# A change to a kernel

A Trainium2 kernel in raw Bass. Each change is traced through the code before it is run; then its result is given, and at the end why.

## The inputs

From the reference program:

~~~python
kernel_name = 'mk_adaln_attn_ffn_d1_seqx_r8_e214e0'
~~~

The reference program's inputs, by name, type and shape:

~~~text
x: float32 [8, 128, 512]
itok_B_0_7: int32 [8]
itok_B_0_23: int32 [8]
L0_cond_W: float32 [512, 512]
L0_cond_Wr: float32 [8, 512]
L0_cond_A: float32 [8, 16, 512]
L0_cond_B: float32 [8, 512, 16]
L0_attn_up_w: float32 [128, 512]
L0_attn_gate_w: float32 [128, 512]
L0_attn_local_point: float32 [128]
L0_attn_local_approx_output: float32 [512, 128]
L0_attn_fuse_weight: float32 [512, 128, 6]
L0_attn_discount_factor: float32 [6]
L0_attn_ffn_gate_w: float32 [1248, 512]
L0_attn_ffn_up_w: float32 [1248, 512]
L0_attn_ffn_down_w: float32 [512, 1248]
L0_cond2_W: float32 [512, 512]
L0_cond2_b: float32 [512]
L0_cond2_lora_As: float32 [32, 512, 16]
L0_cond2_lora_Bs: float32 [32, 16, 512]
L0_ffn_w1: float32 [1376, 512]
L0_ffn_w3: float32 [1376, 512]
L0_ffn_w2: float32 [512, 1376]
L0_ffn_lora_A1: float32 [16, 512]
L0_ffn_lora_B1: float32 [1376, 16]
L0_ffn_lora_A3: float32 [16, 512]
L0_ffn_lora_B3: float32 [1376, 16]
L0_ffn_lora_A2: float32 [16, 1376]
L0_ffn_lora_B2: float32 [512, 16]
~~~

## The kernel

This version passes the check below. Parts that the changes do not touch are left out, as marked.

~~~python
from contextlib import ExitStack
import concourse.bass as bass
from concourse import mybir
ALU = mybir.AluOpType
ACT = mybir.ActivationFunctionType
AX = mybir.AxisListType
F32 = mybir.dt.float32
F32R = mybir.dt.float32r
I32 = mybir.dt.int32
P = 128
BATCH, SEQ, D = 8, 128, 512
TOKENS = BATCH * SEQ
HALVES = 2
N = TOKENS // HALVES
TILES = N // P
KC = D // P
EXPERTS, RANK = 8, 16
SLOTS = 32
ORDERS = 6
THD = 2.5
F1, F2 = 1248, 1376
C1, C2 = -(-F1 // P), -(-F2 // P)
SCALING = 2.0
LANG_BIAS = 5.0
BIG = 3.0e38
P_CA = 0
P_CW = 1
P_CB = P_CW + KC
P_UP = P_CB + 1
P_GATE = P_UP + 1
P_AP = P_GATE + 1
P_F1 = P_AP + 1 + ORDERS
P_D1 = P_F1 + 2 * C1
P_W2 = P_D1 + C1
P_F2 = P_W2 + KC
P_D2 = P_F2 + 2 * C2
PIECES = P_D2 + C2
RING = 4
KS = 96
LO_A = slice(64, 96)
LO_B = slice(32, 64)
S_WR = 0
S_LP = S_WR + KC * EXPERTS
S_B2 = S_LP + 1
S_DISC = S_B2 + KC
S_REV = S_DISC + ORDERS
S_IOTA = S_REV + EXPERTS
S_MASK = S_IOTA + EXPERTS
S_ID = S_MASK + BATCH
S_COLS = S_ID + P
def build(nc, x, ids_b, slot_ids, small, pieces, lora_a, lora_b, stk13, stk2, stk_up, out):
    with ExitStack() as ctx:
        def sb(name, shape, dt=F32):
            return ctx.enter_context(nc.sbuf_tensor(name, shape, dt))
        def sem(name):
            return ctx.enter_context(nc.semaphore(name))
        X = sb("X", [P, HALVES, KC, N])
        H = sb("H", [P, HALVES, KC, 2, N], F32R)
        G = sb("G", [P, HALVES, 11, 2, N], F32R)
        WU = sb("WU", [P, 4, 2, N], F32R)
        raw = sb("raw", [P, RING, N])
        T = sb("T", [P, 8, N])
        ga_raw = sb("ga_raw", [P, BATCH * KC * RANK])
        gb_raw = sb("gb_raw", [P, D])
        sm = sb("sm", [P, S_COLS])
        idb = sb("idb", [P, BATCH], I32)
        idf = sb("idf", [P, BATCH])
        slot_i = sb("slot_i", [1, BATCH], I32)
        slot_f = sb("slot_f", [1, 3, BATCH])
        slot_ok = sb("slot_ok", [1, BATCH], I32)
        coef = sb("coef", [P, ORDERS])
        lang = sb("lang", [P, BATCH, EXPERTS])
        S13 = sb("S13", [KS, 2, D], F32R)
        S2 = sb("S2", [KS, C2 * P + D], F32R)
        SU = sb("SU", [KS, 2, 2, P], F32R)
        su_raw = sb("su_raw", [KS, 2, 2, P])
        lg = sb("lg", [P, 2, TILES, EXPERTS])
        lg2 = sb("lg2", [P, 2, TILES, EXPERTS])
        eq = sb("eq", [P, 4, TILES, EXPERTS])
        one1 = sb("one1", [P, 2, TILES, EXPERTS])
        one2 = sb("one2", [P, 2, TILES, EXPERTS])
        col = sb("col", [P, 2, 8, TILES])
        PB = [ctx.enter_context(nc.psum_tensor(f"pb{i}", [P, N], F32)) for i in range(8)]
        XS = 7
        CW = [G[:, 1, k] for k in range(KC)]
        CA, CB, UPW, GATEW = G[:, 1, 4], G[:, 0, 0], G[:, 1, 5], G[:, 1, 6]
        GATED = [G[:, 0, 1], G[:, 0, 2]]
        APW = [WU[:, m] for m in range(4)] + [G[:, 0, XS + m] for m in range(3)]
        W2 = [G[:, 0, k] for k in range(KC)]
        A2S, B2S = G[:, 0, 4], G[:, 0, 5]
        MASKED = [G[:, 1, 0], G[:, 1, 1]]
        DOWN1 = [WU[:, j] for j in range(4)] + [H[:, j // KC, j % KC] for j in range(C1 - 4)]
        DOWN2 = [WU[:, (j + 2) % 4] for j in range(4)] + [H[:, j // KC, j % KC] for j in range(C2 - 4)]
        LOGITS, LOWB, GATEST = (6, 5), (1, 6), (0, 7)
        BASE1 = ((2, 3, 7, 4), (0, 1, 2, 3))
        UPB, GATEB = (4, 6), (5, 7)
        APB = ((0, 1, 2, 3), (4, 5, 6, 7))
        PAIR = ((0, 1), (2, 3))
        DOWNB = ((4, 5, 6, 7), (0, 1, 2, 3))
        LOW2B = (4, 1)
        BASE2 = ((5, 6, 7, 0), (2, 3, 4, 5))
        MERGE = (6, 7)
        x_in = [[sem(f"x_in{h}{c}") for c in range(KC)] for h in range(HALVES)]
        small_in = sem("small_in")
        ids_in = sem("ids_in")
        slots_in = sem("slots_in")
        raw_in = [sem(f"raw_in{s}") for s in range(RING)]
        lora_a_in, lora_b_in = sem("lora_a_in"), sem("lora_b_in")
        stk_in = sem("stk_in")
        su_in = [sem("su_in0"), sem("su_in1")]
        out_done = sem("out_done")
        logits_done = sem("logits_done")
        low_done = sem("low_done")
        gates_t_done = sem("gates_t_done")
        base_done = sem("base_done")
        upgate_done = sem("upgate_done")
        order_done = sem("order_done")
        approx_done = sem("approx_done")
        f1_done, f2_done = sem("f1_done"), sem("f2_done")
        down1_done, down2_done = sem("down1_done"), sem("down2_done")
        merge_done = sem("merge_done")
        hi_w = sem("hi_w")
        hi_x = sem("hi_x")
        hi_low = sem("hi_low")
        hi_base = sem("hi_base")
        hi_term = sem("hi_term")
        hi_g1, hi_g2 = sem("hi_g1"), sem("hi_g2")
        silu1, silu2 = sem("silu1"), sem("silu2")
        hi_x1 = sem("hi_x1")
        hi_lora = sem("hi_lora")
        hi_stk = sem("hi_stk")
        hi_su = sem("hi_su")
        coef_done = sem("coef_done")
        exp_done = sem("exp_done")
        gates_copied = sem("gates_copied")
        abs_done = sem("abs_done")
        lang_done = sem("lang_done")
        slots_ok = sem("slots_ok")
        w_ready = sem("w_ready")
        x_ready = sem("x_ready")
        low_mul = sem("low_mul")
        low_ready = sem("low_ready")
        base_ready = sem("base_ready")
        logits_read = sem("logits_read")
        gap_done = sem("gap_done")
        gates_done = sem("gates_done")
        delta_done = sem("delta_done")
        term_mul = sem("term_mul")
        term_ready = sem("term_ready")
# ... lines 150 to 160 left out
        def f32(ap):
            return ap.bitcast(F32)
        def raw_slot(p):
            return raw[:, p % RING, :]
        def raw_count(p):
            return 16 * (p // RING + 1)
        def term_count(h, m):
            return 2 * (m - 1) + h + 1
        block = ctx.enter_context(nc.Block())
        @block.sync
        def _(sp):
            for c in range(KC):
                sp.dma_start(X[:, 0, c, :], x[0, c]).then_inc(x_in[0][c], 16)
                if c < RING:
                    sp.dma_start(raw_slot(c), pieces[c]).then_inc(raw_in[c], 16)
            whole = (PIECES - RING) // RING
            with sp.Fori(0, whole) as i:
                for s in range(RING):
                    sp.wait_ge(w_ready, i * RING + s + 1)
                    sp.dma_start(raw[:, s, :], pieces[i * RING + RING + s]).then_inc(raw_in[s], 16)
            for p in range(RING * (whole + 1), PIECES):
                sp.wait_ge(w_ready, p - RING + 1)
                sp.dma_start(raw_slot(p), pieces[p]).then_inc(raw_in[p % RING], 16)
            for h in range(HALVES):
                for c in range(KC):
                    sp.wait_ge(out_ready, KC * h + c + 1)
                    sp.dma_start(out[h, c], X[:, h, c, :]).then_inc(out_done, 16)
            sp.wait_ge(out_done, 16 * HALVES * KC)
        @block.gpsimd
        def _(pool):
            pool.dma_start(slot_i[:], slot_ids).then_inc(slots_in, 16)
            pool.wait_ge(slots_ok, 1)
            for b in range(BATCH):
                s = pool.value_load(slot_ok[0:1, b:b + 1], min_val=0, max_val=SLOTS - 1)
                pool.dma_start(ga_raw[:, b * KC * RANK:(b + 1) * KC * RANK], lora_a[s]).then_inc(lora_a_in, 16)
                pool.dma_start(gb_raw[b * RANK:(b + 1) * RANK, :], lora_b[s]).then_inc(lora_b_in, 16)
            for c in range(2):
                pool.dma_start(su_raw[:, c], stk_up[c]).then_inc(su_in[c], 16)
            pool.wait_ge(term_ready, 2 * (ORDERS + 1))
            pool.dma_start(T[0:KS, 4:6, :], stk13).then_inc(stk_in, 16)
            pool.wait_ge(stk_ready, 1)
            pool.dma_start(T[0:KS, 4:8, :].rearrange("p a n -> p (a n)")[:, 0:C2 * P + D], stk2).then_inc(stk_in, 16)
            for c in range(2, C2):
                pool.wait_ge(su_ready, c - 1)
                pool.dma_start(su_raw[:, c % 2], stk_up[c]).then_inc(su_in[c % 2], 16)
        @block.scalar
        def _(act):
            act.dma_start(sm[:], small).then_inc(small_in, 16)
            act.dma_start(idb[:], ids_b).then_inc(ids_in, 16)
            for c in range(KC):
                act.dma_start(X[:, 1, c, :], x[1, c]).then_inc(x_in[1][c], 16)
            def copy(o, i):
                return nc.scalar.activation(o, i, ACT.Copy)
            def x_hi(h, c):
                act.wait_ge(x_in[h][c], 16)
                copy(G[:, h, XS + c, 0, :], X[:, h, c, :]).then_inc(hi_x, 1)
            def w_hi(p, dst):
                act.wait_ge(raw_in[p % RING], raw_count(p))
                copy(dst[:, 0, :], raw_slot(p)).then_inc(hi_w, 1)
            def gate_weights(h):
                act.wait_ge(gap_done, h + 1)
                nc.scalar.activation(col[:, h, 5, :], col[:, h, 4, :], ACT.Exp).then_inc(exp_done, 1)
            def gate_low(h):
                act.wait_ge(gates_t_done, h + 1)
                if h == 1:
                    act.wait_ge(low_mul, 1)
                copy(T[:, 1, :], PB[GATEST[h]][:]).then_inc(gates_copied, 1)
                act.wait_ge(low_mul, h + 1)
                copy(GATED[h][:, 0, :], T[:, 2 + h, :]).then_inc(hi_low, 1)
            def base_hi(h, c):
                act.wait_ge(base_done, KC * h + c + 1)
                copy(H[:, h, c, 0, :], PB[BASE1[h][c]][:]).then_inc(hi_base, 1)
            x_hi(0, 0)
            w_hi(P_CA, CA)
            for c in range(1, KC):
                x_hi(0, c)
            w_hi(P_CW, CW[0])
            gate_weights(0)
            for k in range(1, KC):
                w_hi(P_CW + k, CW[k])
            w_hi(P_CB, CB)
            act.wait_ge(small_in, 16)
            nc.scalar.activation(coef[:], sm[:, S_DISC:S_DISC + ORDERS], ACT.Exp, scale=-1.0).then_inc(coef_done, 1)
            for c in range(KC):
                x_hi(1, c)
            gate_low(0)
            w_hi(P_UP, UPW)
            w_hi(P_GATE, GATEW)
            for c in range(KC):
                base_hi(0, c)
            gate_weights(1)
            act.wait_ge(coef_done, 1)
            for m in range(ORDERS + 1):
                p = P_AP + m
                act.wait_ge(raw_in[p % RING], raw_count(p))
                if m >= 4:
                    act.wait_ge(base_done, KC)
                scale = coef[:, m - 1:m] if m else 1.0
                nc.scalar.activation(APW[m][:, 0, :], raw_slot(p), ACT.Copy, scale=scale).then_inc(hi_w, 1)
            gate_low(1)
            for c in range(KC):
                base_hi(1, c)
            def term_hi(h, m):
                if m == 0:
                    act.wait_ge(upgate_done, 2 * h + 1)
                    src = PB[UPB[h]][:]
                else:
                    act.wait_ge(term_mul, term_count(h, m))
                    src = T[:, 4 + 2 * h + m % 2, :]
                copy(G[:, h, m, 0, :], src).then_inc(hi_term, 1)
            for h in range(HALVES):
                term_hi(h, 0)
                act.wait_ge(delta_done, 2 * h + 1)
                nc.scalar.activation(T[:, 2 + h, :], T[:, h, :], ACT.Abs).then_inc(abs_done, 1)
                term_hi(h, 1)
            for m in range(2, ORDERS + 1):
                for h in range(HALVES):
                    term_hi(h, m)
            def ffn_unit(c, h, done, silu, g_mul, hi_g, first):
                act.wait_ge(done, 4 * c + 2 * h + 1)
                if not first:
                    act.wait_ge(g_mul, 2 * c + h - 1)
                nc.scalar.activation(T[:, h, :], PB[PAIR[h][0]][:], ACT.Silu).then_inc(silu, 1)
                act.wait_ge(g_mul, 2 * c + h + 1)
                copy(G[:, h, c, 0, :] if isinstance(c, int) else G[:, h, bass.ds(c, 1), 0, :],
                     T[:, 2 + h, :]).then_inc(hi_g, 1)
            for c in range(2):
                for k in range(2):
                    act.wait_ge(order_done, 2 * c + k + 1)
                    w_hi(P_F1 + 2 * c + k, WU[:, 2 * c + k])
            def ffn1_body(c, par, count):
                for h in range(HALVES):
                    ffn_unit(c, h, f1_done, silu1, g_mul1, hi_g1, False if not isinstance(c, int) else c == 0)
                act.wait_ge(f1_done, 4 * c + 4)
                for k in range(2):
                    s, n = count(k)
                    act.wait_ge(raw_in[s], n)
                    copy(WU[:, 2 * par + k, 0, :], raw[:, s, :]).then_inc(hi_w, 1)
            def static_count(p0):
                return lambda k: ((p0 + k) % RING, raw_count(p0 + k))
# ... lines 301 to 309 left out
            act.wait_ge(stk_in, 16)
            copy(S13[:], T[0:KS, 4:6, :]).then_inc(hi_stk, 1)
            act.wait_ge(stk_in, 32)
            stk_flat = T[0:KS, 4:8, :].rearrange("p a n -> p (a n)")[:, 0:C2 * P + D]
            copy(S2[:], stk_flat).then_inc(hi_stk, 1)
            def x1_hi(h):
                act.wait_ge(down1_done, KC * (h + 1))
                for c in range(KC):
                    act.wait_ge(x1_done, KC * h + c + 1)
                    copy(G[:, h, XS + c, 0, :], X[:, h, c, :]).then_inc(hi_x1, 1)
# ... lines 320 to 328 left out
            def su_hi(c, s):
                if s is None:
                    s = c % 2
                act.wait_ge(su_in[s], 16 * (c // 2 + 1) if isinstance(c, int) else c)
                copy(SU[:, s], su_raw[:, s]).then_inc(hi_su, 1)
            for c in range(2):
                su_hi(c, c)
            def low_hi(h):
                act.wait_ge(low_mul, HALVES + h + 1)
                copy(MASKED[h][:, 0, :], T[:, h, :]).then_inc(hi_low, 1)
            def base2_hi(h, c):
                act.wait_ge(base_done, KC * (HALVES + h) + c + 1)
                nc.scalar.activation(H[:, h, c, 0, :], PB[BASE2[h][c]][:], ACT.Identity,
                                     bias=sm[:, S_B2 + c:S_B2 + c + 1]).then_inc(hi_base, 1)
            def merged_hi(c, k):
                p = P_F2 + 2 * c + k
                act.wait_ge(merged, 2 * c + k + 1)
                copy(WU[:, 2 * c + k, 0, :], raw_slot(p)).then_inc(hi_w, 1)
# ... lines 347 to 355 left out
            def ffn2_body(c, par, su_n, raw_k, first):
                if su_n is not None:
                    act.wait_ge(su_in[par], su_n)
                    act.wait_ge(merge_done, 2 * c + 2)
                    copy(SU[:, par], su_raw[:, par]).then_inc(hi_su, 1)
                for h in range(HALVES):
                    ffn_unit(c, h, f2_done, silu2, g_mul2, hi_g2, first)
                act.wait_ge(f2_done, 4 * c + 4)
                for k in range(2):
                    act.wait_ge(merged, 2 * c + 4 + k + 1)
                    copy(WU[:, 2 * par + k, 0, :], raw[:, raw_k(k), :]).then_inc(hi_w, 1)
            def ring2(par):
                return lambda k: (P_F2 + 2 * (par + 2) + k) % RING
# ... lines 369 to 375 left out
            for j in range(4, C2):
                act.wait_ge(merged, 2 * C2 + j + 1)
                copy(DOWN2[j][:, 0, :], raw_slot(P_D2 + j)).then_inc(hi_w, 1)
        @block.vector
        def _(dve):
            steps = [0]
            def step(ins):
                steps[0] += 1
                ins.then_inc(dve_step, 1)
                dve.wait_ge(dve_step, steps[0])
            V = nc.vector
            def lo(dst, full, hi):
                return V.tensor_tensor(dst, full, f32(hi), ALU.subtract)
            def x_lo(h, c):
                dve.wait_ge(hi_x, KC * h + c + 1)
                lo(G[:, h, XS + c, 1, :], X[:, h, c, :], G[:, h, XS + c, 0, :]).then_inc(x_ready, 1)
            def w_lo(p, dst):
                dve.wait_ge(hi_w, p + 1)
                lo(dst[:, 1, :], raw_slot(p), dst[:, 0, :]).then_inc(w_ready, 1)
            def small_col(a, n=1):
                return sm[:, a:a + n]
            full4 = [P, TILES, EXPERTS]
            def over_e(ap):
                return ap.unsqueeze(2).to_broadcast(full4)
            rev = small_col(S_REV, EXPERTS).unsqueeze(1).to_broadcast(full4)
            def first_max(h, logits, m, k, one):
                step(V.tensor_reduce(col[:, h, m, :], logits, AX.X, ALU.max))
                step(V.tensor_tensor(eq[:, 2 * h, :, :], logits, over_e(col[:, h, m, :]), ALU.is_equal))
                step(V.tensor_tensor(eq[:, 2 * h + 1, :, :], eq[:, 2 * h, :, :], rev, ALU.mult))
                step(V.tensor_reduce(col[:, h, k, :], eq[:, 2 * h + 1, :, :], AX.X, ALU.max))
                step(V.tensor_tensor(one, rev, over_e(col[:, h, k, :]), ALU.is_equal))
            def route(h):
                dve.wait_ge(logits_done, h + 1)
                ps = PB[LOGITS[h]][:, 0:TILES * EXPERTS].rearrange("p (t e) -> p t e", t=TILES)
                V.scalar_tensor_tensor(lg[:, h], lang[:, TILES * h:TILES * (h + 1), :], LANG_BIAS, ps,
                                       ALU.mult, ALU.add).then_inc(logits_read, 1)
                dve.wait_ge(logits_read, h + 1)
                first_max(h, lg[:, h], 0, 1, one1[:, h])
                step(V.scalar_tensor_tensor(lg2[:, h], one1[:, h], -BIG, lg[:, h], ALU.mult, ALU.add))
                first_max(h, lg2[:, h], 2, 3, one2[:, h])
                V.tensor_tensor(col[:, h, 4, :], col[:, h, 2, :], col[:, h, 0, :], ALU.subtract).then_inc(gap_done, 1)
            def gates(h):
                dve.wait_ge(exp_done, h + 1)
                step(V.tensor_scalar(col[:, h, 6, :], col[:, h, 5, :], 1.0, 1.0 / SCALING, ALU.add, ALU.mult))
                step(V.reciprocal(col[:, h, 6, :], col[:, h, 6, :]))
                step(V.tensor_tensor(col[:, h, 7, :], col[:, h, 5, :], col[:, h, 6, :], ALU.mult))
                step(V.tensor_tensor(one1[:, h], one1[:, h], over_e(col[:, h, 6, :]), ALU.mult))
                step(V.tensor_tensor(one2[:, h], one2[:, h], over_e(col[:, h, 7, :]), ALU.mult))
                step(V.tensor_tensor(one1[:, h], one1[:, h], one2[:, h], ALU.add))
                if h == 1:
                    dve.wait_ge(gates_t_done, 1)
                V.tensor_copy(T[:, 0, :].rearrange("p (a r) -> p a r", r=RANK),
                              one1[:, h].rearrange("p t e -> p (t e)").unsqueeze(2)
                              .to_broadcast([P, TILES * EXPERTS, RANK])).then_inc(gates_done, 1)
            def gate_low(h):
                dve.wait_ge(low_done, h + 1)
                dve.wait_ge(gates_copied, h + 1)
                V.tensor_tensor(T[:, 2 + h, :], PB[LOWB[h]][:], T[:, 1, :], ALU.mult).then_inc(low_mul, 1)
                dve.wait_ge(hi_low, h + 1)
                lo(GATED[h][:, 1, :], T[:, 2 + h, :], GATED[h][:, 0, :]).then_inc(low_ready, 1)
            def base_lo(h, c):
                dve.wait_ge(hi_base, KC * h + c + 1)
                lo(H[:, h, c, 1, :], PB[BASE1[h][c]][:], H[:, h, c, 0, :]).then_inc(base_ready, 1)
            x_lo(0, 0)
            w_lo(P_CA, CA)
            dve.wait_ge(small_in, 16)
            dve.wait_ge(ids_in, 16)
            step(V.tensor_copy(idf[:], idb[:]))
            V.tensor_tensor(lang[:], sm[:, S_IOTA:S_IOTA + EXPERTS].unsqueeze(1).to_broadcast([P, BATCH, EXPERTS]),
                            idf[:].unsqueeze(2).to_broadcast([P, BATCH, EXPERTS]), ALU.is_equal).then_inc(lang_done, 1)
            dve.wait_ge(lang_done, 1)
            for c in range(1, KC):
                x_lo(0, c)
            w_lo(P_CW, CW[0])
            route(0)
            for k in range(1, KC):
                w_lo(P_CW + k, CW[k])
            w_lo(P_CB, CB)
            gates(0)
            for c in range(KC):
                x_lo(1, c)
            gate_low(0)
            dve.wait_ge(slots_in, 16)
            step(V.tensor_copy(slot_f[:, 0, :], slot_i[:]))
            step(V.tensor_scalar(slot_f[:, 1, :], slot_f[:, 0, :], 0.0, float(SLOTS), ALU.is_lt, ALU.mult))
            step(V.tensor_tensor(slot_f[:, 2, :], slot_f[:, 0, :], slot_f[:, 1, :], ALU.add))
            V.tensor_scalar(slot_ok[:], slot_f[:, 2, :], 0.0, SLOTS - 1.0, ALU.max, ALU.min).then_inc(slots_ok, 1)
            w_lo(P_UP, UPW)
            w_lo(P_GATE, GATEW)
            for c in range(KC):
                base_lo(0, c)
            route(1)
            gates(1)
            dve.wait_ge(coef_done, 1)
            for m in range(ORDERS + 1):
                p = P_AP + m
                dve.wait_ge(hi_w, p + 1)
                if m == 0:
                    lo(APW[m][:, 1, :], raw_slot(p), APW[m][:, 0, :]).then_inc(w_ready, 1)
                else:
                    V.scalar_tensor_tensor(APW[m][:, 1, :], raw_slot(p), coef[:, m - 1:m], f32(APW[m][:, 0, :]),
                                           ALU.mult, ALU.subtract).then_inc(w_ready, 1)
            gate_low(1)
            for c in range(KC):
                base_lo(1, c)
            def term(h, m):
                q = T[:, 4 + 2 * h + m % 2, :]
                if m == 1:
                    a, b = PB[UPB[h]][:], T[:, h, :]
                else:
                    a, b = T[:, 4 + 2 * h + (m - 1) % 2, :], T[:, 2 + h if m == 5 else h, :]
                    dve.wait_ge(term_mul, term_count(h, m - 1))
                V.tensor_tensor(q, a, b, ALU.mult).then_inc(term_mul, 1)
            lows = [0]
            def term_lo(h, m):
                lows[0] += 1
                dve.wait_ge(hi_term, lows[0])
                src = T[:, 4 + 2 * h + m % 2, :] if m else PB[UPB[h]][:]
                lo(G[:, h, m, 1, :], src, G[:, h, m, 0, :]).then_inc(term_ready, 1)
            for h in range(HALVES):
                term_lo(h, 0)
                dve.wait_ge(upgate_done, 2 * h + 2)
                V.tensor_scalar(T[:, h, :], PB[GATEB[h]][:], small_col(S_LP), None, ALU.subtract).then_inc(delta_done, 1)
                dve.wait_ge(delta_done, 2 * h + 1)
                term(h, 1)
                dve.wait_ge(abs_done, h + 1)
                V.scalar_tensor_tensor(T[:, 2 + h, :], T[:, 2 + h, :], THD, T[:, h, :], ALU.is_le,
                                       ALU.mult).then_inc(delta_done, 1)
                term_lo(h, 1)
            for m in range(2, ORDERS + 1):
                for h in range(HALVES):
                    if m == 5:
                        dve.wait_ge(delta_done, 2 * h + 2)
                    term(h, m)
                for h in range(HALVES):
                    term_lo(h, m)
# ... lines 512 to 514 left out
            for h in range(HALVES):
                for c in range(KC):
                    dve.wait_ge(approx_done, KC * h + c + 1)
                    V.tensor_tensor(X[:, h, c, :], PB[APB[h][c]][:], X[:, h, c, :], ALU.add).then_inc(res_added, 1)
            def ffn_unit(c, h, done, silu, g_mul, hi_g, g_ready):
                dve.wait_ge(done, 4 * c + 2 * h + 2)
                dve.wait_ge(silu, 2 * c + h + 1)
                V.tensor_tensor(T[:, 2 + h, :], PB[PAIR[h][1]][:], T[:, h, :], ALU.mult).then_inc(g_mul, 1)
                dve.wait_ge(hi_g, 2 * c + h + 1)
                g = G[:, h, c, :, :] if isinstance(c, int) else G[:, h, bass.ds(c, 1), :, :].rearrange("p a b n -> p (a b) n")
                lo(g[:, 1, :], T[:, 2 + h, :], g[:, 0, :]).then_inc(g_ready, 1)
            def split_up(n0, par, slot):
                for k in range(2):
                    dve.wait_ge(hi_w, n0 + k)
                    lo(WU[:, 2 * par + k, 1, :], raw[:, slot(k), :], WU[:, 2 * par + k, 0, :]).then_inc(w_ready, 1)
            def ffn1_body(c, par):
                for h in range(HALVES):
                    ffn_unit(c, h, f1_done, silu1, g_mul1, hi_g1, g_ready1)
                split_up(2 * c + (P_F1 + 4 + 1), par, lambda k: (P_F1 + 2 * (par + 2) + k) % RING)
# ... lines 534 to 548 left out
            def x1(h):
                for c in range(KC):
                    dve.wait_ge(down1_done, KC * h + c + 1)
                    dve.wait_ge(res_added, KC * h + c + 1)
                    V.tensor_tensor(X[:, h, c, :], PB[DOWNB[h][c]][:], X[:, h, c, :], ALU.add).then_inc(x1_done, 1)
                for c in range(KC):
                    dve.wait_ge(hi_x1, KC * h + c + 1)
                    lo(G[:, h, XS + c, 1, :], X[:, h, c, :], G[:, h, XS + c, 0, :]).then_inc(x1_ready, 1)
# ... lines 557 to 566 left out
            def su_lo(s, n):
                dve.wait_ge(hi_su, n)
                V.tensor_tensor(SU[LO_B, s], su_raw[LO_B, s], f32(SU[LO_B, s]), ALU.subtract).then_inc(su_ready, 1)
            for c in range(2):
                su_lo(c, c + 1)
            def mask_low(h):
                dve.wait_ge(low_done, HALVES + h + 1)
                mask = sm[:, S_MASK + TILES * h:S_MASK + TILES * (h + 1)].unsqueeze(2).to_broadcast([P, TILES, P])
                V.scalar_tensor_tensor(T[:, h, :].rearrange("p (t n) -> p t n", t=TILES),
                                       PB[LOW2B[h]][:].rearrange("p (t n) -> p t n", t=TILES), SCALING, mask,
                                       ALU.mult, ALU.mult).then_inc(low_mul, 1)
                dve.wait_ge(hi_low, HALVES + h + 1)
                lo(MASKED[h][:, 1, :], T[:, h, :], MASKED[h][:, 0, :]).then_inc(low_ready, 1)
            def base2_lo(h, c):
                dve.wait_ge(hi_base, KC * (HALVES + h) + c + 1)
                V.scalar_tensor_tensor(H[:, h, c, 1, :], PB[BASE2[h][c]][:], small_col(S_B2 + c), f32(H[:, h, c, 0, :]),
                                       ALU.add, ALU.subtract).then_inc(base_ready, 1)
            def merge(bank, dst, n):
                dve.wait_ge(merge_done, n)
                V.scalar_tensor_tensor(dst, PB[bank][:], SCALING, dst, ALU.mult, ALU.add).then_inc(merged, 1)
            def merge_up(c):
                for k in range(2):
                    p = P_F2 + 2 * c + k
                    dve.wait_ge(raw_in[p % RING], raw_count(p))
                    merge(MERGE[k], raw_slot(p), 2 * c + k + 1)
                for k in range(2):
                    w_lo(P_F2 + 2 * c + k, WU[:, 2 * c + k])
# ... lines 594 to 601 left out
            def ffn2_body(c, par, su, count):
                if su:
                    su_lo(par, c + 3)
                ffn_unit(c, 0, f2_done, silu2, g_mul2, hi_g2, g_ready2)
                for k in range(2):
                    s, n = count(k)
                    dve.wait_ge(raw_in[s], n)
                    merge(MERGE[k], raw[:, s, :], 2 * c + 4 + k + 1)
                ffn_unit(c, 1, f2_done, silu2, g_mul2, hi_g2, g_ready2)
                split_up(2 * c + (P_F2 + 4 + 1), par, lambda k: count(k)[0])
            def static_count(p0):
                return lambda k: ((p0 + k) % RING, raw_count(p0 + k))
# ... lines 614 to 626 left out
            for h in range(HALVES):
                for c in range(KC):
                    dve.wait_ge(down2_done, KC * h + c + 1)
                    dve.wait_ge(x1_done, KC * h + c + 1)
                    V.tensor_tensor(X[:, h, c, :], PB[DOWNB[h][c]][:], X[:, h, c, :], ALU.add).then_inc(out_ready, 1)
        @block.tensor
        def _(pe):
            def product(o, w, xx, cols, start, stop):
                pe.matmul(o, w[:, 1, cols], xx[:, 0, :], start=start, stop=False)
                pe.matmul(o, w[:, 0, cols], xx[:, 1, :], start=False, stop=False)
                return pe.matmul(o, w[:, 0, cols], xx[:, 0, :], start=False, stop=stop)
            def chunk(k):
                return slice(k * P, (k + 1) * P)
            def logits(h):
                pe.wait_ge(small_in, 16)
                for c in range(KC):
                    pe.wait_ge(x_in[h][c], 16)
                for t in range(TILES):
                    for k in range(KC):
                        mm = pe.matmul(PB[LOGITS[h]][:, t * EXPERTS:(t + 1) * EXPERTS], X[:, h, k, chunk(t)],
                                       sm[:, S_WR + k * EXPERTS:S_WR + (k + 1) * EXPERTS],
                                       start=(k == 0), stop=(k == KC - 1))
                mm.then_inc(logits_done, 1)
            def low_rank(h, w, bank, ready, n):
                for k in range(KC):
                    pe.wait_ge(ready, n + k + 1)
                    mm = product(PB[bank][:], w, G[:, h, XS + k], chunk(k), k == 0, k == KC - 1)
                mm.then_inc(low_done, 1)
            def base(h, banks, ws, p0, frees):
                for k in range(KC):
                    pe.wait_ge(w_ready, p0 + k + 1)
                    for o in range(KC):
                        if k == 0 and frees[o] is not None:
                            pe.wait_ge(*frees[o])
                        product(PB[banks[o]][:], ws[k], G[:, h, XS + k], chunk(o), k == 0, False)
            def add_low(h, banks, w, low, n):
                pe.wait_ge(low_ready, n)
                for o in range(KC):
                    product(PB[banks[o]][:], w, low, chunk(o), False, True).then_inc(base_done, 1)
            def transpose_gates(h):
                pe.wait_ge(gates_done, h + 1)
                for t in range(TILES):
                    mm = pe.transpose(PB[GATEST[h]][:, chunk(t)], T[:, 0, chunk(t)], sm[:, S_ID:S_ID + P])
                mm.then_inc(gates_t_done, 1)
            logits(0)
            pe.wait_ge(w_ready, P_CA + 1)
            low_rank(0, CA, LOWB[0], x_ready, 0)
            base(0, BASE1[0], CW, P_CW, [None] * KC)
            transpose_gates(0)
            pe.wait_ge(w_ready, P_CB + 1)
            add_low(0, BASE1[0], CB, GATED[0], 1)
            logits(1)
            pe.wait_ge(logits_read, 1)
            low_rank(1, CA, LOWB[1], x_ready, KC)
            base(1, BASE1[1], CW, P_CW, [(gates_copied, 1), (low_mul, 1), (base_ready, 1), (base_ready, 2)])
            pe.wait_ge(base_ready, 3)
            transpose_gates(1)
            add_low(1, BASE1[1], CB, GATED[1], 2)
            frees = {0: (base_ready, 4), 1: (logits_read, 2), 2: (low_mul, 2), 3: (gates_copied, 2)}
            for h in range(HALVES):
                for k in range(2):
                    pe.wait_ge(w_ready, (P_UP, P_GATE)[k] + 1)
                    pe.wait_ge(*frees[2 * h + k])
                    for c in range(KC):
                        pe.wait_ge(base_ready, KC * h + c + 1)
                        mm = product(PB[(UPB, GATEB)[k][h]][:], (UPW, GATEW)[k], H[:, h, c], chunk(c), c == 0, c == KC - 1)
                    mm.then_inc(upgate_done, 1)
            def ready_count(h, m):
                return 2 * h + m + 1 if m < 2 else 2 * m + h + 1
            for m in range(ORDERS + 1):
                pe.wait_ge(w_ready, P_AP + m + 1)
                for h in range(HALVES):
                    pe.wait_ge(term_ready, ready_count(h, m))
                    for o in range(KC):
                        if m == 0 and h == 0:
                            pe.wait_ge(base_ready, KC + o + 1)
                        if m == 0 and h == 1 and o == 0:
                            pe.wait_ge(delta_done, 3)
                            pe.wait_ge(term_mul, 2)
                            pe.wait_ge(term_ready, 3)
                        mm = product(PB[APB[h][o]][:], APW[m], G[:, h, m], chunk(o), m == 0, m == ORDERS)
                        if m == ORDERS:
                            mm.then_inc(approx_done, 1)
                if m < 4:
                    last_order = mm
                    last_order.then_inc(order_done, 1)
            def ffn_unit(c, par, h, done, g_mul, first):
                for k in range(2):
                    if not first:
                        if k == 0:
                            pe.wait_ge(g_mul, 2 * c + h - 1)
                    for d in range(KC):
                        mm = product(PB[PAIR[h][k]][:], WU[:, 2 * par + k], H[:, h, d], chunk(d), d == 0, d == KC - 1)
                    mm.then_inc(done, 1)
            def ffn1_body(c, par, first=False):
                pe.wait_ge(w_ready, 2 * c + (P_F1 + 2))
                for h in range(HALVES):
                    if first:
                        pe.wait_ge(res_added, KC * 0 + 2 * h + 2)
                    ffn_unit(c, par, h, f1_done, g_mul1, first)
# ... lines 727 to 731 left out
            def down(h, j, last, slots, p0, done, g_ready, banks):
                pe.wait_ge(w_ready, p0 + j + 1)
                pe.wait_ge(g_ready, 2 * j + h + 1)
                for o in range(KC):
                    mm = product(PB[banks[o]][:], slots[j], G[:, h, j], chunk(o), j == 0, j == last)
                    if j == last:
                        mm.then_inc(done, 1)
            pe.wait_ge(res_added, HALVES * KC)
            for j in range(C1):
# ... lines 741 to 752 left out
            def merge_up(c, par):
                pe.wait_ge(su_ready, c + 1)
                for k in range(2):
                    if isinstance(c, int) and c == 0:
                        pe.wait_ge(base_ready, HALVES * KC + k + 2)
                    else:
                        pe.wait_ge(merged, 2 * c + k - 1)
                    for d in range(KC):
                        mm = pe.matmul(PB[MERGE[k]][:, chunk(d)], S13[:, k, chunk(d)], SU[:, par, k, :], start=True, stop=True)
                    mm.then_inc(merge_done, 1)
            def merge_down(j, bank):
                pe.matmul(PB[bank][:], S2[:, chunk(j)], S2[:, C2 * P:], start=True, stop=True).then_inc(merge_done, 1)
# ... lines 765 to 771 left out
            def ffn2_body(c, par, between, first=False):
                pe.wait_ge(w_ready, 2 * c + (P_F2 + 2))
                if first:
                    pe.wait_ge(low_mul, HALVES + 2)
                ffn_unit(c, par, 0, f2_done, g_mul2, first)
                between()
                if first:
                    pe.wait_ge(base_ready, 2 * HALVES * KC)
                ffn_unit(c, par, 1, f2_done, g_mul2, first)
            ffn2_body(0, 0, lambda: merge_up(2, 0), True)
# ... lines 782 to 787 left out
                def merge_first():
                    for k in range(2):
                        pe.wait_ge(merged, 2 * (C2 - 1 + n) + k + 1)
                        merge_down(2 * n + k, MERGE[k])
                ffn2_body(C2 - 2 + n, (C2 - 2 + n) % 2, merge_first)
            def merge_next(j):
                if j < 6:
                    pe.wait_ge(g_mul2, 2 * C2 - 1)
                else:
                    pe.wait_ge(merged, 2 * C2 + j - 1)
                merge_down(j, j % 2)
# ... lines 799 to 808 left out
def kernel(**inputs):
# ... lines 810 to 812 left out
    a = {k: np.asarray(v) for k, v in inputs.items()}
    def by_chunk(w):
        return w.T.reshape(-1, P, w.shape[0]).transpose(1, 0, 2)
    def padded(w, rows):
        return np.concatenate([w, np.zeros((rows - w.shape[0],) + w.shape[1:], w.dtype)])
    xs = a["x"].reshape(HALVES, N, KC, P).transpose(0, 2, 3, 1)
    pieces = []
    pieces.append(by_chunk(a["L0_cond_A"].reshape(EXPERTS * RANK, D)).reshape(P, D))
    pieces += list(by_chunk(a["L0_cond_W"]).transpose(1, 0, 2))
    pieces.append(a["L0_cond_B"].transpose(0, 2, 1).reshape(EXPERTS * RANK, D))
    pieces.append(by_chunk(a["L0_attn_up_w"]).reshape(P, D))
    pieces.append(by_chunk(a["L0_attn_gate_w"]).reshape(P, D))
    pieces.append(a["L0_attn_local_approx_output"].T)
    pieces += list(a["L0_attn_fuse_weight"].transpose(2, 1, 0))
    def ffn(gate, up, down, chunks):
        g, u = (by_chunk(padded(w, chunks * P)).reshape(P, KC, chunks, P) for w in (gate, up))
        got = []
        for c in range(chunks):
            got += [g[:, :, c].reshape(P, D), u[:, :, c].reshape(P, D)]
        return got, list(padded(down.T, chunks * P).reshape(chunks, P, D))
# ... lines 833 to 835 left out
    pieces = np.stack(pieces)
    def stacked(w):
        return np.concatenate([padded(w, 32)] * 3)
# ... lines 839 to 847 left out
        np.eye(P, dtype=np.float32),
# ... lines 849 to 863 left out
    for name, v in arrays.items():
        v = np.ascontiguousarray(v)
        given[f"in_{name}"] = v
        args.append(nc.dram_tensor(f"in_{name}", v.shape, mybir.dt.from_np(v.dtype), kind="ExternalInput").ap())
    args.append(nc.dram_tensor("out_x", (HALVES, KC, P, N), F32, kind="ExternalOutput").ap())
# ... lines 869 to 872 left out
~~~

## The check

Each version is built for the chip and then run in the instruction-level simulator with its race detector on. The run must end, and the outputs must be finite and agree with the reference within bounds. A version can fail by a data race, a semaphore race, a deadlock, NaN or inf, wrong values, a read of memory that it has not written, or a refusal by the build. The simulator fills memory that was never written with NaN and refuses most reads of bytes that still belong to an earlier tile.

## Change 1, to the kernel above

~~~diff
--- before.py
+++ after.py
@@ -7,6 +7,7 @@
 F32 = mybir.dt.float32
 F32R = mybir.dt.float32r
 I32 = mybir.dt.int32
+BF16 = mybir.dt.bfloat16
 P = 128
 BATCH, SEQ, D = 8, 128, 512
 TOKENS = BATCH * SEQ
@@ -23,9 +24,9 @@
 SCALING = 2.0
 LANG_BIAS = 5.0
 BIG = 3.0e38
-P_CA = 0
-P_CW = 1
-P_CB = P_CW + KC
+P_CW = 0
+P_CA = P_CW + KC
+P_CB = P_CA + 1
 P_UP = P_CB + 1
 P_GATE = P_UP + 1
 P_AP = P_GATE + 1
@@ -35,6 +36,7 @@
 P_F2 = P_W2 + KC
 P_D2 = P_F2 + 2 * C2
 PIECES = P_D2 + C2
+WARM = 10
 RING = 4
 KS = 96
 LO_A = slice(64, 96)
@@ -68,6 +70,8 @@
         slot_i = sb("slot_i", [1, BATCH], I32)
         slot_f = sb("slot_f", [1, 3, BATCH])
         slot_ok = sb("slot_ok", [1, BATCH], I32)
+        WR = sb("WR", [P, KC, 2, EXPERTS], F32R)
+        warm = sb("warm", [P, N], BF16)
         coef = sb("coef", [P, ORDERS])
         lang = sb("lang", [P, BATCH, EXPERTS])
         S13 = sb("S13", [KS, 2, D], F32R)
@@ -91,8 +95,8 @@
         MASKED = [G[:, 1, 0], G[:, 1, 1]]
         DOWN1 = [WU[:, j] for j in range(4)] + [H[:, j // KC, j % KC] for j in range(C1 - 4)]
         DOWN2 = [WU[:, (j + 2) % 4] for j in range(4)] + [H[:, j // KC, j % KC] for j in range(C2 - 4)]
-        LOGITS, LOWB, GATEST = (6, 5), (1, 6), (0, 7)
-        BASE1 = ((2, 3, 7, 4), (0, 1, 2, 3))
+        LOGITS, LOWB, GATEST = (0, 2), (1, 6), (0, 7)
+        BASE1 = ((3, 7, 4, 5), (0, 1, 2, 3))
         UPB, GATEB = (4, 6), (5, 7)
         APB = ((0, 1, 2, 3), (4, 5, 6, 7))
         PAIR = ((0, 1), (2, 3))
@@ -109,6 +113,7 @@
         stk_in = sem("stk_in")
         su_in = [sem("su_in0"), sem("su_in1")]
         out_done = sem("out_done")
+        warm_ready = sem("warm_ready")
         logits_done = sem("logits_done")
         low_done = sem("low_done")
         gates_t_done = sem("gates_t_done")
@@ -121,6 +126,7 @@
         merge_done = sem("merge_done")
         hi_w = sem("hi_w")
         hi_x = sem("hi_x")
+        hi_wr = sem("hi_wr")
         hi_low = sem("hi_low")
         hi_base = sem("hi_base")
         hi_term = sem("hi_term")
@@ -134,6 +140,7 @@
         exp_done = sem("exp_done")
         gates_copied = sem("gates_copied")
         abs_done = sem("abs_done")
+        wr_ready = sem("wr_ready")
         lang_done = sem("lang_done")
         slots_ok = sem("slots_ok")
         w_ready = sem("w_ready")
@@ -188,6 +195,7 @@
             sp.wait_ge(out_done, 16 * HALVES * KC)
         @block.gpsimd
         def _(pool):
+            pool.memset(warm[:], 0.0).then_inc(warm_ready, 1)
             pool.dma_start(slot_i[:], slot_ids).then_inc(slots_in, 16)
             pool.wait_ge(slots_ok, 1)
             for b in range(BATCH):
@@ -230,25 +238,23 @@
             def base_hi(h, c):
                 act.wait_ge(base_done, KC * h + c + 1)
                 copy(H[:, h, c, 0, :], PB[BASE1[h][c]][:]).then_inc(hi_base, 1)
-            x_hi(0, 0)
-            w_hi(P_CA, CA)
-            for c in range(1, KC):
-                x_hi(0, c)
-            w_hi(P_CW, CW[0])
-            gate_weights(0)
-            for k in range(1, KC):
-                w_hi(P_CW + k, CW[k])
-            w_hi(P_CB, CB)
             act.wait_ge(small_in, 16)
             nc.scalar.activation(coef[:], sm[:, S_DISC:S_DISC + ORDERS], ACT.Exp, scale=-1.0).then_inc(coef_done, 1)
+            copy(WR[:, :, 0, :], sm[:, S_WR:S_WR + KC * EXPERTS].rearrange("p (k e) -> p k e", k=KC)).then_inc(hi_wr, 1)
+            for c in range(KC):
+                x_hi(0, c)
+                w_hi(P_CW + c, CW[c])
+            w_hi(P_CA, CA)
             for c in range(KC):
                 x_hi(1, c)
+            w_hi(P_CB, CB)
+            gate_weights(0)
             gate_low(0)
+            gate_weights(1)
+            for c in range(KC):
+                base_hi(0, c)
             w_hi(P_UP, UPW)
             w_hi(P_GATE, GATEW)
-            for c in range(KC):
-                base_hi(0, c)
-            gate_weights(1)
             act.wait_ge(coef_done, 1)
             for m in range(ORDERS + 1):
                 p = P_AP + m
@@ -258,8 +264,6 @@
                 scale = coef[:, m - 1:m] if m else 1.0
                 nc.scalar.activation(APW[m][:, 0, :], raw_slot(p), ACT.Copy, scale=scale).then_inc(hi_w, 1)
             gate_low(1)
-            for c in range(KC):
-                base_hi(1, c)
             def term_hi(h, m):
                 if m == 0:
                     act.wait_ge(upgate_done, 2 * h + 1)
@@ -273,6 +277,9 @@
                 act.wait_ge(delta_done, 2 * h + 1)
                 nc.scalar.activation(T[:, 2 + h, :], T[:, h, :], ACT.Abs).then_inc(abs_done, 1)
                 term_hi(h, 1)
+                if h == 0:
+                    for c in range(KC):
+                        base_hi(1, c)
             for m in range(2, ORDERS + 1):
                 for h in range(HALVES):
                     term_hi(h, m)
@@ -406,9 +413,10 @@
                 step(V.tensor_tensor(one, rev, over_e(col[:, h, k, :]), ALU.is_equal))
             def route(h):
                 dve.wait_ge(logits_done, h + 1)
-                ps = PB[LOGITS[h]][:, 0:TILES * EXPERTS].rearrange("p (t e) -> p t e", t=TILES)
-                V.scalar_tensor_tensor(lg[:, h], lang[:, TILES * h:TILES * (h + 1), :], LANG_BIAS, ps,
-                                       ALU.mult, ALU.add).then_inc(logits_read, 1)
+                ps = PB[LOGITS[h]][:, 0:TILES * 2 * EXPERTS].rearrange("p (t a e) -> p t a e", t=TILES, a=2)
+                step(V.scalar_tensor_tensor(lg2[:, h], lang[:, TILES * h:TILES * (h + 1), :], LANG_BIAS, ps[:, :, 0, :],
+                                            ALU.mult, ALU.add))
+                V.tensor_tensor(lg[:, h], ps[:, :, 1, :], lg2[:, h], ALU.add).then_inc(logits_read, 1)
                 dve.wait_ge(logits_read, h + 1)
                 first_max(h, lg[:, h], 0, 1, one1[:, h])
                 step(V.scalar_tensor_tensor(lg2[:, h], one1[:, h], -BIG, lg[:, h], ALU.mult, ALU.add))
@@ -436,25 +444,29 @@
             def base_lo(h, c):
                 dve.wait_ge(hi_base, KC * h + c + 1)
                 lo(H[:, h, c, 1, :], PB[BASE1[h][c]][:], H[:, h, c, 0, :]).then_inc(base_ready, 1)
-            x_lo(0, 0)
-            w_lo(P_CA, CA)
+            for c in range(KC):
+                x_lo(0, c)
+                w_lo(P_CW + c, CW[c])
             dve.wait_ge(small_in, 16)
+            dve.wait_ge(hi_wr, 1)
+            lo(WR[:, :, 1, :], sm[:, S_WR:S_WR + KC * EXPERTS].rearrange("p (k e) -> p k e", k=KC),
+               WR[:, :, 0, :]).then_inc(wr_ready, 1)
             dve.wait_ge(ids_in, 16)
             step(V.tensor_copy(idf[:], idb[:]))
             V.tensor_tensor(lang[:], sm[:, S_IOTA:S_IOTA + EXPERTS].unsqueeze(1).to_broadcast([P, BATCH, EXPERTS]),
                             idf[:].unsqueeze(2).to_broadcast([P, BATCH, EXPERTS]), ALU.is_equal).then_inc(lang_done, 1)
             dve.wait_ge(lang_done, 1)
-            for c in range(1, KC):
-                x_lo(0, c)
-            w_lo(P_CW, CW[0])
+            w_lo(P_CA, CA)
+            for c in range(KC):
+                x_lo(1, c)
+            w_lo(P_CB, CB)
             route(0)
-            for k in range(1, KC):
-                w_lo(P_CW + k, CW[k])
-            w_lo(P_CB, CB)
             gates(0)
-            for c in range(KC):
-                x_lo(1, c)
             gate_low(0)
+            route(1)
+            for c in range(KC):
+                base_lo(0, c)
+            gates(1)
             dve.wait_ge(slots_in, 16)
             step(V.tensor_copy(slot_f[:, 0, :], slot_i[:]))
             step(V.tensor_scalar(slot_f[:, 1, :], slot_f[:, 0, :], 0.0, float(SLOTS), ALU.is_lt, ALU.mult))
@@ -462,10 +474,6 @@
             V.tensor_scalar(slot_ok[:], slot_f[:, 2, :], 0.0, SLOTS - 1.0, ALU.max, ALU.min).then_inc(slots_ok, 1)
             w_lo(P_UP, UPW)
             w_lo(P_GATE, GATEW)
-            for c in range(KC):
-                base_lo(0, c)
-            route(1)
-            gates(1)
             dve.wait_ge(coef_done, 1)
             for m in range(ORDERS + 1):
                 p = P_AP + m
@@ -476,8 +484,6 @@
                     V.scalar_tensor_tensor(APW[m][:, 1, :], raw_slot(p), coef[:, m - 1:m], f32(APW[m][:, 0, :]),
                                            ALU.mult, ALU.subtract).then_inc(w_ready, 1)
             gate_low(1)
-            for c in range(KC):
-                base_lo(1, c)
             def term(h, m):
                 q = T[:, 4 + 2 * h + m % 2, :]
                 if m == 1:
@@ -502,6 +508,9 @@
                 V.scalar_tensor_tensor(T[:, 2 + h, :], T[:, 2 + h, :], THD, T[:, h, :], ALU.is_le,
                                        ALU.mult).then_inc(delta_done, 1)
                 term_lo(h, 1)
+                if h == 0:
+                    for c in range(KC):
+                        base_lo(1, c)
             for m in range(2, ORDERS + 1):
                 for h in range(HALVES):
                     if m == 5:
@@ -638,14 +647,20 @@
             def chunk(k):
                 return slice(k * P, (k + 1) * P)
             def logits(h):
-                pe.wait_ge(small_in, 16)
-                for c in range(KC):
-                    pe.wait_ge(x_in[h][c], 16)
+                pe.wait_ge(wr_ready, 1)
+                pe.wait_ge(x_ready, KC * (h + 1))
                 for t in range(TILES):
+                    o = PB[LOGITS[h]][:, t * 2 * EXPERTS:(t + 1) * 2 * EXPERTS]
                     for k in range(KC):
-                        mm = pe.matmul(PB[LOGITS[h]][:, t * EXPERTS:(t + 1) * EXPERTS], X[:, h, k, chunk(t)],
-                                       sm[:, S_WR + k * EXPERTS:S_WR + (k + 1) * EXPERTS],
+                        xk = G[:, h, XS + k]
+                        if k:
+                            pe.matmul(o[:, 0:EXPERTS], xk[:, 1, chunk(t)], WR[:, k, 0, :],
+                                      start=False, stop=False, skip_group_check=True)
+                        mm = pe.matmul(o, xk[:, 0, chunk(t)], WR[:, k, :, :].rearrange("p a e -> p (a e)"),
                                        start=(k == 0), stop=(k == KC - 1))
+                        if k == 0:
+                            pe.matmul(o[:, 0:EXPERTS], xk[:, 1, chunk(t)], WR[:, k, 0, :],
+                                      start=False, stop=False, skip_group_check=True)
                 mm.then_inc(logits_done, 1)
             def low_rank(h, w, bank, ready, n):
                 for k in range(KC):
@@ -668,21 +683,29 @@
                 for t in range(TILES):
                     mm = pe.transpose(PB[GATEST[h]][:, chunk(t)], T[:, 0, chunk(t)], sm[:, S_ID:S_ID + P])
                 mm.then_inc(gates_t_done, 1)
+            pe.wait_ge(warm_ready, 1)
+            for _ in range(WARM):
+                pe.matmul(PB[LOGITS[1]][:], warm[:, 0:P], warm[:], start=True, stop=True)
+            def x_and_w():
+                for k in range(KC):
+                    pe.wait_ge(x_ready, k + 1)
+                    pe.wait_ge(w_ready, P_CW + k + 1)
+                    for o in range(KC):
+                        product(PB[BASE1[0][o]][:], CW[k], G[:, 0, XS + k], chunk(o), k == 0, False)
+            x_and_w()
             logits(0)
             pe.wait_ge(w_ready, P_CA + 1)
             low_rank(0, CA, LOWB[0], x_ready, 0)
-            base(0, BASE1[0], CW, P_CW, [None] * KC)
+            logits(1)
+            pe.wait_ge(logits_read, 1)
             transpose_gates(0)
+            low_rank(1, CA, LOWB[1], x_ready, KC)
             pe.wait_ge(w_ready, P_CB + 1)
             add_low(0, BASE1[0], CB, GATED[0], 1)
-            logits(1)
-            pe.wait_ge(logits_read, 1)
-            low_rank(1, CA, LOWB[1], x_ready, KC)
-            base(1, BASE1[1], CW, P_CW, [(gates_copied, 1), (low_mul, 1), (base_ready, 1), (base_ready, 2)])
-            pe.wait_ge(base_ready, 3)
+            base(1, BASE1[1], CW, P_CW, [(gates_copied, 1), (low_mul, 1), (logits_read, 2), (base_ready, 1)])
+            pe.wait_ge(base_ready, 2)
             transpose_gates(1)
-            add_low(1, BASE1[1], CB, GATED[1], 2)
-            frees = {0: (base_ready, 4), 1: (logits_read, 2), 2: (low_mul, 2), 3: (gates_copied, 2)}
+            frees = {0: (base_ready, 3), 1: (base_ready, 4), 2: (low_mul, 2), 3: (gates_copied, 2)}
             for h in range(HALVES):
                 for k in range(2):
                     pe.wait_ge(w_ready, (P_UP, P_GATE)[k] + 1)
@@ -691,25 +714,24 @@
                         pe.wait_ge(base_ready, KC * h + c + 1)
                         mm = product(PB[(UPB, GATEB)[k][h]][:], (UPW, GATEW)[k], H[:, h, c], chunk(c), c == 0, c == KC - 1)
                     mm.then_inc(upgate_done, 1)
+                if h == 0:
+                    add_low(1, BASE1[1], CB, GATED[1], 2)
             def ready_count(h, m):
                 return 2 * h + m + 1 if m < 2 else 2 * m + h + 1
-            for m in range(ORDERS + 1):
+            for m, h in [(0, 0), (1, 0), (0, 1), (1, 1)] + [(m, h) for m in range(2, ORDERS + 1) for h in range(HALVES)]:
                 pe.wait_ge(w_ready, P_AP + m + 1)
-                for h in range(HALVES):
-                    pe.wait_ge(term_ready, ready_count(h, m))
-                    for o in range(KC):
-                        if m == 0 and h == 0:
-                            pe.wait_ge(base_ready, KC + o + 1)
-                        if m == 0 and h == 1 and o == 0:
-                            pe.wait_ge(delta_done, 3)
-                            pe.wait_ge(term_mul, 2)
-                            pe.wait_ge(term_ready, 3)
-                        mm = product(PB[APB[h][o]][:], APW[m], G[:, h, m], chunk(o), m == 0, m == ORDERS)
-                        if m == ORDERS:
-                            mm.then_inc(approx_done, 1)
-                if m < 4:
-                    last_order = mm
-                    last_order.then_inc(order_done, 1)
+                pe.wait_ge(term_ready, ready_count(h, m))
+                for o in range(KC):
+                    if m == 0 and h == 0:
+                        pe.wait_ge(base_ready, KC + o + 1)
+                    if m == 0 and h == 1 and o == 0:
+                        pe.wait_ge(delta_done, 3)
+                        pe.wait_ge(term_mul, 2)
+                    mm = product(PB[APB[h][o]][:], APW[m], G[:, h, m], chunk(o), m == 0, m == ORDERS)
+                    if m == ORDERS:
+                        mm.then_inc(approx_done, 1)
+                if m < 4 and h == 1:
+                    mm.then_inc(order_done, 1)
             def ffn_unit(c, par, h, done, g_mul, first):
                 for k in range(2):
                     if not first:
@@ -816,9 +838,8 @@
     def padded(w, rows):
         return np.concatenate([w, np.zeros((rows - w.shape[0],) + w.shape[1:], w.dtype)])
     xs = a["x"].reshape(HALVES, N, KC, P).transpose(0, 2, 3, 1)
-    pieces = []
+    pieces = list(by_chunk(a["L0_cond_W"]).transpose(1, 0, 2))
     pieces.append(by_chunk(a["L0_cond_A"].reshape(EXPERTS * RANK, D)).reshape(P, D))
-    pieces += list(by_chunk(a["L0_cond_W"]).transpose(1, 0, 2))
     pieces.append(a["L0_cond_B"].transpose(0, 2, 1).reshape(EXPERTS * RANK, D))
     pieces.append(by_chunk(a["L0_attn_up_w"]).reshape(P, D))
     pieces.append(by_chunk(a["L0_attn_gate_w"]).reshape(P, D))
~~~

### Trace

1. The diff, hunk by hunk.
- `BF16` is added.
- Pieces are renumbered: CW 0..3, CA 4, CB 5. UP=6, GATE=7 and AP=8 keep their numbers.
- `WARM = 10` is added.
- New SBUF: `WR` (256 B per partition) and `warm` (1 KiB).
- Banks: LOGITS (0,2), BASE1[0] (3,7,4,5).
- New semaphores: `warm_ready`, `hi_wr`, `wr_ready`.
- gpsimd: a memset of `warm`.
- scalar: reordered head; `base_hi(1,c)` moves inside the term loop after `term_hi(0,1)`.
- vector: `route` sums two PSUM column groups; the head is reordered; `base_lo(1,c)` moves after `term_lo(0,1)`.
- tensor: split logits, warm matmuls, `x_and_w`, new `frees`; `add_low(1)` moves after the first half's up/gate; the order loop is flattened.
- host: the piece list is reordered to match.

2. Do the piece stream and its counters still agree? Scalar issues CW0..3, CA, CB, UP, GATE, AP0..6. Vector issues `w_lo` in that same order, so `hi_w` ≥ p+1 and `w_ready` = p+1 hold. The first ring reuse is p=4 (CA) into slot 0 after `w_ready` 1, which CW0's low part provides. `hi_x` runs 1..4 for half 0 and 5..8 for half 1 on both engines. The host list puts cond_W first, then cond_A, then cond_B. This closes.

3. New operands. `warm` is written by `pool.memset`, and `pe.wait_ge(warm_ready, 1)` precedes its read. `WR` hi is written after `small_in`; its low part follows `hi_wr`, and the logits wait `wr_ready`. Each `route` instruction has one PSUM input: the first reads `ps[:, :, 0, :]` with `lang`, the second reads `ps[:, :, 1, :]` with `lg2`. The `step` after the first orders `lg2`. SBUF: the large tensors are about 196 KiB (G 88, H 32, X, WU and T 16 each, raw 8, the rest about 20), the small ones about 3 KiB, and the new ones 1.25 KiB. That is near 200, under the roughly 208 KiB that the Trainium skill's SBUF page gives as usable.

4. Does the logits accumulation lose a partial sum? For t=0, k=0 the 16-column matmul has start=True, then the 8-column low term adds onto set bits. For k=1, 2 and 3 the low term adds, then the 16 columns add. For t=1 the start clears the bank's bits but not data, as the PSUM page says, and t=0 has finished by then. The last trip t=3 writes columns 48..63, and `route` reads 64. Values are kept. The warm matmuls share bank 2 but precede logits(1) on the same engine, whose start=True overwrites.

5. Bank reuse in the head.
- Bank 0: logits(0), read by route(0), then the transpose after `logits_read` 1, then base(1) after `gates_copied` 1.
- Bank 1: low_rank(0), freed by `low_mul` 1.
- Bank 2: freed by `logits_read` 2.
- Bank 3: freed by `base_ready` 1.
- Bank 7: `base_ready` 2 before transpose_gates(1).
- Banks 4 and 5: `base_ready` 3 and 4 before up and gate.
- Bank 6: `low_mul` 2. Bank 7 again: `gates_copied` 2.
Every reuse has its wait.

6. Can the head hang? Vector reaches route(0) after `w_lo(P_CB)`, while scalar has already issued that high part. Gap 1 lets scalar give exp 1, then gates(0), transpose, gate_low(0). Tensor then runs low_rank(1) and add_low(0). Vector's route(1) gives gap 2 before its `base_lo(0,c)`, so scalar's gate_weights(1) and base_hi(0,c) proceed. gates(1) then finds exp 2. UP, GATE and the AP pieces follow, and gate_low(1) supplies `low_ready` 2. No cycle.

7. Can the moved half-1 base hang? Tensor runs up(0), gate(0), add_low(1), then up(1), which needs `base_ready` 5..8. Vector reaches those after `term_lo(0,1)`; that needs `upgate_done` 2, already given. Scalar's `base_hi(1,c)` needs `base_done` 5..8 from add_low(1). The chain ends.

8. Which SBUF does the delayed `add_low(1, BASE1[1], CB, GATED[1], 2)` still read? The unchanged line is `CA, CB, UPW, GATEW = G[:, 1, 4], G[:, 0, 0], ...`, so CB is `G[:, 0, 0]`. GATED[1] is `G[:, 0, 2]`. The term loop writes `copy(G[:, h, m, 0, :], src)`. For (h,m) = (0,0) that is the high half of `G[:, 0, 0]`, which is CB.

9. What orders that write after the last CB read? `term_hi(0, 0)` only does `act.wait_ge(upgate_done, 2 * h + 1)`, i.e. 1. In the old order both add_low calls preceded every up product, so `upgate_done` 1 implied that CB was finished; the Trainium skill's tensor page has matmuls complete in program order. In the new order `upgate_done` 1 comes from up(0), before gate(0) and before add_low(1). Scalar's preceding instructions do not help: gate_low(1) waits `gates_t_done` 2 and `low_mul` 2, both earlier than add_low(1). Scalar's `base_done` waits before this point stop at 4.

10. The low half has the same gap. Vector's `term_lo(0, 0)` waits `hi_term` 1 and writes `G[:, 0, 0, 1, :]`; its earlier waits include `hi_low` 2 but no `base_done`. add_low(1) reads `w[:, 1, cols]` and `w[:, 0, cols]` for o=0..3, twelve matmuls, after `low_ready` 2. That increment is vector's last instruction before term_lo(0,0), and scalar's hi_low 2 is its last before term_hi(0,0). So nothing holds either overwrite until the twelve reads are done. Half 1's base would also mix in up-projection values instead of cond_B weights.

11. Remaining aliases. GATED[1] in `G[:, 0, 2]` is overwritten by term_hi(0,2), after scalar has waited `base_done` 8 in base_hi(1,c). GATED[0] in `G[:, 0, 1]` was read before `base_done` 4. `G[:, 1, 0..3]` (CW) is last read by base(1), before upgate. APW 4..6 over x half 0 waits `base_done` 4, after logits(0) and low_rank(0). In the flattened loop, the dropped `term_ready` 3 equals `ready_count(1,0)` = 3. Those close.

12. Weighing: steps 8 to 10 show a write to CB by scalar, and another by vector, unordered with add_low(1)'s reads on every schedule. A race detector should report it before the wrong outputs are compared. Values could also differ, but the race is expected first. The left-out lines are not in this path. The forecast is a data race on `G[:, 0, 0]`.

Verdict before the run: it fails with a data race (chance of passing: 4 in 100).

### Result

The version failed with a data race.

~~~text
RaceCondition: Single-core race (core 0)
READ(G) without proper synchronization with prior op WRITE(G) which is DVE instruction #81, but this READ is only synchronized with DVE instructions through #80.
Prior Instruction I-970 : DVE TensorTensor wait:S[hi_term]>=1 out=[dt.float32r@G_set+512:[[22528, 128], [1, 512]]] in=[dt.float32@pb4_set:[[512, 128], [1, 512]], dt.float32@G_set:[[22528, 128], [1, 512]]] op=AluOpType.subtract  update:S[term_ready]++1
Current Instruction I-1894 :  PE Matmult wait:S[low_ready]>=2 out=[dt.float32@pb0_set:[[512, 128], [1, 512]]] in=[dt.float32r@G_set+2048:[[22528, 128], [1, 512]], dt.float32r@G_set+512:[[22528, 128], [1, 128]]] start_tensor_calc=False stop_tensor_calc=False tile_size=(128, 128) tile_position=(0, 0) 
~~~

## Trying a fix

Step 10 found it: DVE #81, reading pb4 and raising term_ready, is term_lo(0, 0); its write at G_set+512 is CB's low half, which PE I-1894 still reads in add_low(1). CB needs a slot that stays unwritten until base_done 8; G[:, 0, 3] is one, with no added wait.

~~~diff
--- before.py
+++ after.py
@@ -88,5 +88,5 @@
         XS = 7
         CW = [G[:, 1, k] for k in range(KC)]
-        CA, CB, UPW, GATEW = G[:, 1, 4], G[:, 0, 0], G[:, 1, 5], G[:, 1, 6]
+        CA, CB, UPW, GATEW = G[:, 1, 4], G[:, 0, 3], G[:, 1, 5], G[:, 1, 6]
         GATED = [G[:, 0, 1], G[:, 0, 2]]
         APW = [WU[:, m] for m in range(4)] + [G[:, 0, XS + m] for m in range(3)]
~~~

Slot 3 of half 0 is first overwritten by term_hi(0, 3), after scalar's base_hi(1, c) waits through base_done 8; term_lo(0, 3) follows through hi_term. No printed head line uses that slot, and W2 takes it only later. No count or space total changes. The remaining risk is a left-out use, or a later fault of the reordered head that the first race hid; the printed waits for banks, T and APW close. Chance of passing: 88 in 100.

The patched version passed the check.

The pass confirms that moving CB to `G[:, 0, 3]` is enough for this check; the patched version was not run on a chip. It cures the fault: the twelve reads finish before that slot's next writer, with no wait added and the moved `add_low(1, ...)` kept. It gives up only a slot idle in the head. By the printed code, a `base_done` 8 wait before `term_hi(0, 0)` would also order both writes; that was not run.

## Why change 1 failed

A wait before an overwrite protects an aliased slot only when the increment it counts comes after the last read of the slot's old contents. The rule comes from the code's missing wait and from the Trainium skill's overview, which calls unsynchronised access to one memory a real hazard. Before the change both add_low calls preceded up(0), so the wait for up(0) covered CB. A chip could multiply by up-projection values instead of cond_B (not run).

The trace in hindsight. Steps 8 to 10 decided it, and they hold. Step 10 reached the reported vector write; the scalar write of step 9 is not named in the message. Recounted: twelve matmuls in add_low(1), `base_done` 4 before the overwrite and 8 after `base_hi(1, c)`, `ready_count(1,0)` = 3, last logits columns 48..63, about 200 KiB of SBUF. The patched version keeps the same orders and buffer sizes, so its pass settles for the check the doubts on hangs, bank reuse, split logits and space in steps 2 to 7. No decisive step rested on left-out lines.

To carry over. When a matmul moves later past a product whose semaphore releases the next writer, list every aliased slot it still reads and check that the first overwrite is ordered after that matmul completes, by its own wait or through an earlier one on its engine or a chain of waits; a wait for the earlier product does not do it.
